# A change to a kernel

A Trainium2 kernel in raw Bass. Each change is traced through the code before it is run; then its result is given, and at the end why.

## The inputs

The reference program's inputs, by name, type and shape:

~~~text
x: float32 [3125, 128]
src: int32 [100000]
dst: int32 [100000]
edge_type_200: int32 [100000]
L0_gnn_rel_embed: float32 [200, 128]
L0_gnn_W_r1: float32 [128, 128]
L0_gnn_W_sl1: float32 [128, 128]
L0_gnn_W_el1: float32 [128, 128]
L0_gnn_W_r2: float32 [128, 128]
L0_gnn_W_sl2: float32 [128, 128]
L0_gnn_W_el2: float32 [128, 128]
L1_gnn_Wqk: float32 [128, 128]
L1_gnn_bqk: float32 [128]
L1_gnn_Wv: float32 [128, 128]
L1_gnn_bv: float32 [128]
L1_gnn_Wo: float32 [128, 128]
L1_gnn_bo: float32 [128]
L1_gnn_gamma: float32 [128]
L1_gnn_beta: float32 [128]
~~~

## The kernel

This version passes the check below. Parts that the changes do not touch are left out, as marked.

~~~python
from contextlib import ExitStack
import numpy as np
import concourse.bass as bass
from concourse import mybir
F32 = mybir.dt.float32
F16 = mybir.dt.float16
BF16 = mybir.dt.bfloat16
I32 = mybir.dt.int32
ALU = mybir.AluOpType
ACT = mybir.ActivationFunctionType
AX = mybir.AxisListType
N = 3125
E = 100000
D = 128
RELS = 200
NP = 125
NB = N // NP
TILES = E // NP
RH = 2
RL = RELS // RH
PL = NB + RH
GT = 4
GROUPS = TILES // GT
# ... lines 24 to 26 left out
WG = 39
HA = 13
HBK = NB - HA
ER = 100
EB = TILES // ER
EPS = 1e-5
# ... lines 33 to 39 left out
def build_counts(nc, ctx, T, src, dst, rel, x, parts_dram):
    counts, work = T["counts"], T["work"]
# ... lines 42 to 50 left out
    at = 0
# ... lines 52 to 67 left out
    ones = view(work, at, ER, NP, F32)
# ... lines 69 to 78 left out
    one_over, eps, power, zero = (stat[:, k:k + 1] for k in range(4, 8))
# ... lines 80 to 83 left out
    at = 0
# ... lines 85 to 95 left out
    base = view(work, 4 * EB * ER + 64, NP, GROUPS, F32)
# ... lines 97 to 117 left out
    with nc.Block() as block:
# ... lines 119 to 134 left out
        def _(pe):
            pe.wait_ge(consts, 5)
            for a, out in enumerate((pe_dst, pe_src, pe_rel)):
                pe.wait_ge(as_float, a + 1)
                for b in range(EB):
                    k, c = divmod(b, EB // 2)
                    last = pe.transpose(out[0:NP, k, c * ER:(c + 1) * ER], edges_f[:, a, b, :], ident[0:ER, 0:ER])
                last.then_inc(turned, 1)
            pe.wait_ge(diag_done, 1)
            for b in range(EB):
                k, c = divmod(b, EB // 2)
                last = pe.matmul(pe_min[0:NP, k, c * ER:(c + 1) * ER], ones[:, :], diag[:, b, :], start=True, stop=True)
# ... lines 147 to 202 left out
    with nc.Block() as block:
        @block.vector
        def _(dve):
            with dve.Fori(0, BATCHES // 2) as it:
                for hb in range(2):
# ... lines 208 to 214 left out
                    last = None
                    for out, key, n in ((m, key_m, NB * W), (r, key_r, RH * WG)):
                        last = dve.tensor_tensor(out.rearrange("p t (c two) -> p t c two", two=2),
# ... lines 218 to 221 left out
        def _(pool):
# ... lines 223 to 226 left out
            with pool.Fori(0, NB) as j:
# ... lines 228 to 248 left out
                ins = pool.tensor_tensor(stat[:, 1:2], stat[:, 1:2], one_over, ALU.mult)
# ... lines 250 to 258 left out
                pool.tensor_tensor(split[:, 2, :], x_in, split[:, 1, :], ALU.subtract).then_inc(norm_mid, 1)
                pool.wait_ge(norm_mid, j * 2 + 2)
                pool.dma_start(parts_dram[bass.ds(j * NP, NP), :], split.rearrange("p s f -> p (s f)")).then_inc(parts_out, 16)
                pool.wait_ge(parts_out, j * 16 + 16)
        @block.tensor
        def _(pe):
            regs = [[pe.alloc_register(f"place{g}_{k}") for k in range(1 + GT)] for g in range(4)]
            with pe.Fori(0, BATCHES // 2) as it:
                pe.reg_load([x for y in regs for x in y], places[0:1, bass.ds(it * 4 + 1, 4), :])
                for hb in range(2):
                    lo, m, r = ring[hb]
                    pe.wait_ge(ring_ready, it * 2 + (hb + 1))
                    for g in range(2):
# ... lines 272 to 278 left out
                        for t in range(GT):
# ... lines 280 to 282 left out
                            pe.matmul(win[0][:, :, bass.ds(d0, W)], lo[:, k, 0, :],
                                      m[:, k, 0:HA * W].rearrange("p (h d) -> p h d", d=W), start=s, stop=False, skip_group_check=True)
                            pe.matmul(win[1][:, :, bass.ds(d0, W)], lo[:, k, 0, :],
                                      m[:, k, HA * W:].rearrange("p (h d) -> p h d", d=W), start=s, stop=False, skip_group_check=True)
                            last = pe.matmul(c[:, 0:RH * WG], lo[:, k, 1, :], r[:, k, :], start=s, stop=False)
                        if g:
                            last.then_inc(ring_free, 1)
                        for w, put, done, h0, h1 in ((win[0], put_a, sum_a, 0, HA), (win[1], put_b, sum_b, HA, NB), (win[2], put_r, sum_r, NB, PL)):
                            pe.wait_ge(put, grp)
                            pe.matmul(w, ident_h[:, :], counts[:, h0:h1, bass.ds(at0, WG)], start=False, stop=True,
                                      skip_group_check=w is not win[2]).then_inc(done, 1)
        @block.scalar
        def _(act):
            regs = [act.alloc_register(f"start{g}") for g in range(8)]
            with act.Fori(0, GROUPS // 8) as it:
                for g in range(8):
                    act.reg_load(regs[g], places[0:1, bass.ds(it * 8 + (g + 1), 1), 0:1])
                    at0 = act.snap(regs[g], donate=True, min_val=0, max_val=N - WG)
                    for p, n, put, done, h0, h1 in ((banks[g % 2][0], HA, put_a, sum_a, 0, HA), (banks[g % 2][1], HBK, put_b, sum_b, HA, NB),
                                                    (banks[g % 2][2], RH, put_r, sum_r, NB, PL)):
                        act.wait_ge(done, it * 8 + (g + 1))
                        act.copy(counts[:, h0:h1, bass.ds(at0, WG)],
# ... lines 305 to 307 left out
def check_counts(nc, ctx, T, src, dst, rel, parts_dram, rel_embed, w_r, w_sl, w_el):
    counts, work, small = T["counts"], T["work"], T["small"]
# ... lines 310 to 313 left out
    norm, iso, some = small[:, 0, :], small[:, 1, :], small[:, 2, :]
    at = PARTS_B
    def place(rows, cols, dt, size):
# ... lines 317 to 319 left out
        assert at <= PARTS_B + HN_B
# ... lines 321 to 330 left out
    ps_deg = local.enter_context(nc.psum_tensor("c_deg", [128, 512], F32))
# ... lines 332 to 334 left out
    ones_set, deg_done, deg_step, root_done, bad_ready, bad_sum, flagged = (
        sem(n) for n in ("ones_set", "deg_done", "deg_step", "root_done", "bad_ready", "bad_sum", "flagged"))
# ... lines 337 to 339 left out
    with nc.Block() as block:
# ... lines 341 to 357 left out
        def _(pool):
# ... lines 359 to 361 left out
            with pool.If_ne(flag, 0):
                pool.iota(ramp_i, pattern=[[1, NP]], base=0, channel_multiplier=0).then_inc(ramp_set, 1)
        def degrees(pe, done):
            for j in range(NB):
                for h in range(RH):
                    last = pe.matmul(ps_deg[0:NP, j:j + 1], counts[0:RL, NB + h, j * NP:(j + 1) * NP], ones_h, start=h == 0, stop=h == RH - 1)
            last.then_inc(done, 1)
        @block.tensor
        def _(pe):
            pe.wait_ge(ones_set, 2)
# ... lines 372 to 391 left out
        def norms(dve):
            dve.tensor_scalar(iso, ps_deg[0:NP, 0:NB], 0.0, None, ALU.is_equal).then_inc(deg_step, 1)
            dve.tensor_scalar(some, ps_deg[0:NP, 0:NB], 0.0, None, ALU.is_gt).then_inc(deg_step, 1)
            dve.tensor_scalar(norm, ps_deg[0:NP, 0:NB], 1.0, None, ALU.max).then_inc(deg_step, 1)
        @block.scalar
        def _(act):
            act.wait_ge(deg_step, 3)
            act.activation(norm, norm, ACT.Sqrt).then_inc(root_done, 1)
# ... lines 400 to 402 left out
            with act.If_ne(flag, 0):
                act.wait_ge(deg_step, 7)
                act.activation(norm, norm, ACT.Sqrt).then_inc(root_done, 1)
        @block.vector
        def _(dve):
            dve.memset(one, 1.0).then_inc(ones_set, 1)
            dve.memset(ones_h, 1.0).then_inc(ones_set, 1)
            dve.wait_ge(deg_done, 1)
            norms(dve)
            dve.tensor_reduce(top, ps_deg[0:NP, 0:NB], AX.X, ALU.max).then_inc(ones_set, 1)
            dve.wait_ge(ones_set, 3)
            dve.scalar_tensor_tensor(bad, top, float(MOST), T["outside"][:, :], ALU.is_ge, ALU.add).then_inc(bad_ready, 1)
            dve.wait_ge(root_done, 1)
# ... lines 416 to 419 left out
            for s in range(3):
                dve.tensor_copy(rel_parts[:, :, s, :], rel_f).then_inc(rel_step, 1)
                dve.wait_ge(rel_step, 2 * s + 1)
                dve.tensor_tensor(rel_f, rel_f, rel_parts[:, :, s, :], ALU.subtract).then_inc(rel_step, 1)
# ... lines 424 to 427 left out
            with dve.If_ne(flag, 0):
# ... lines 429 to 436 left out
                for p0, p1, keys, rows in PLANES:
                    with dve.Fori(p0, p1) as j:
                        with dve.Fori(0, NB) as c:
                            with dve.Fori(1, TILES + 1) as t:
                                dve.wait_ge(used, (j * NB + c) * TILES + t)
                                dve.tensor_tensor(hot_l, ramp, keys[:, bass.ds(t - 1, 1)].broadcast_to([NP, NP]), ALU.is_equal)
                                dve.tensor_tensor(hot_r, ramp, dest[:, bass.ds(t - 1, 1)].broadcast_to([NP, NP]), ALU.is_equal).then_inc(hot, 1)
                            dve.wait_ge(block_sum, j * NB + c + 1)
                            dve.tensor_copy(counts[0:rows, bass.ds(j, 1), bass.ds(c * NP, NP)].rearrange("p o d -> p (o d)"),
                                            ps_cnt[0:rows, 0:NP]).then_inc(block_out, 1)
                            dve.tensor_scalar(dest, dest, float(-NP), None, ALU.add).then_inc(again, 1)
                            dve.wait_ge(again, 2 * j + (j * NB + c) + 1)
                        dve.tensor_scalar(dest, dest, float(N), None, ALU.add).then_inc(again, 1)
                        dve.tensor_scalar(keys, keys, float(-rows), None, ALU.add).then_inc(again, 1)
# ... lines 451 to 453 left out
                dve.wait_ge(root_done, 2)
                dve.reciprocal(norm, norm).then_inc(deg_step, 1)
    local.close()
def places_of_layers(work):
    at = 0
    found = {}
    def place(name, rows, cols, dt, size):
# ... lines 461 to 463 left out
        assert at <= WORK
# ... lines 465 to 477 left out
LB = 2
PARTS_B = NB * 3 * D * 2
HN_B = NB * D * 4
def message_layer(nc, ctx, T, layer, w_r, w_sl, w_el, aux):
    counts, work, small, ident, ident_h = T["counts"], T["work"], T["small"], T["ident"], T["ident_h"]
# ... lines 483 to 489 left out
    at = P1["end"]
    def place(rows, cols, dt, size):
# ... lines 492 to 494 left out
        assert at <= WORK
# ... lines 496 to 499 left out
    if last_layer:
# ... lines 501 to 504 left out
        bn = place(NP, LB * 6, F32, 4).rearrange("p (b k) -> p b k", k=6)
        mv = place(NP, LB * 2, F32, 4).rearrange("p (b k) -> p b k", k=2)
        rstd = place(NP, LB, F32, 4)
        mark = place(1, 1, F32, 4)
        power = place(NP, 1, F32, 4)
        power_set = sem("power_set")
        qk_t = hn
    norm, iso, some = small[:, 0, :], small[:, 1, :], small[:, 2, :]
# ... lines 513 to 515 left out
    ps_h, ps_g, ps_s, ps_a = ps("ps_h", [128, 512]), ps("ps_g", [128, 512]), ps("ps_s", [128, 512]), ps("ps_a", [128, 512])
    ps_x, ps_q = ps("ps_x", [128, 512]), ps("ps_q", [128, 512])
    self_v = ps_s[0:NP, :].rearrange("p (b k f) -> p b k f", b=LB, k=2)
# ... lines 519 to 523 left out
    self_done, agg_done, el_out, step, chunk_done = sem("self_done"), sem("agg_done"), sem("el_out"), sem("step"), sem("chunk_done")
    x_in, x2_ready, x2_out, h3_ready, h3_out = sem("x_in"), sem("x2_ready"), sem("x2_out"), sem("h3_ready"), sem("h3_out")
    var_done, root_done, h3_turned, h3_t_out, qk_done, qk_out = (sem(n) for n in ("var_done", "root_done", "h3_turned", "h3_t_out", "qk_done", "qk_out"))
    FULL = NB // LB
    with nc.Block() as block:
        @block.sync
        def _(sp):
            if last_layer:
# ... lines 532 to 536 left out
                def chunk(c, nb):
                    known = isinstance(c, int)
                    at, before, this = (v if known else sp.snap(v) for v in (c * (LB * NP), c * 16, c + 1))
                    rows = lambda v: v[bass.ds(at, nb * NP), :].rearrange("(b p) f -> p b f", p=NP)
                    if not known or c > 0:
                        sp.wait_ge(h3_out, before)
                        sp.wait_ge(h3_turned, c)
                    sp.dma_start(xc[:, 0:nb, :], rows(aux["x"])).then_inc(x_in, 16)
                    sp.wait_ge(x2_ready, this)
                    sp.dma_start(rows(aux["x2"]), tmp[:, 0:nb, :]).then_inc(x2_out, 16)
                    sp.wait_ge(h3_ready, this)
                    sp.dma_start(rows(aux["h3"]), xc[:, 0:nb, :]).then_inc(h3_out, 16)
                chunk(0, LB)
                with sp.Fori(1, FULL) as c:
                    chunk(c, LB)
                chunk(FULL, NB - FULL * LB)
# ... lines 553 to 555 left out
        def _(pool):
            if last_layer:
                def root(c, nb):
                    pool.wait_ge(var_done, c + 1)
                    pool.tensor_tensor(rstd[:, 0:nb], mv[:, 0:nb, 1], power.broadcast_to([NP, nb]), ALU.pow).then_inc(root_done, 1)
                pool.memset(power, -0.5).then_inc(power_set, 1)
                pool.wait_ge(power_set, 1)
                root(0, LB)
                with pool.Fori(1, FULL) as c:
                    root(c, LB)
                root(FULL, NB - FULL * LB)
        @block.tensor
        def _(pe):
            def own(c, nb):
                for b in range(nb):
                    for s in range(3):
                        if isinstance(c, int):
                            lhs = parts[:, c * LB + b, s, :]
                        else:
                            lhs = parts[:, bass.ds(c * LB + b, 1), s, :].rearrange("p o f -> p (o f)")
                        last = pe.matmul(ps_h[:, b * NP:(b + 1) * NP], lhs, ident_h[0:NP, 0:NP], start=s == 0, stop=s == 2)
                last.then_inc(turned, 1)
            def sums(c, nb, first=False):
                cols = bass.ds(c * (LB * NP), nb * NP)
                for j in range(NB):
                    if first and j % 5 == 0:
                        (pe.wait_ge(parts_ready, 2 * (j // 5) + 2) if last_layer else pe.wait_ge(parts_in[j // 5], 16))
                    for s in range(3):
                        pe.matmul(ps_g[:, 0:nb * NP], parts[:, j, s, :], counts[0:NP, j, cols], start=j == 0 and s == 0, stop=False)
                for h in range(RH):
                    for s in range(3):
                        last = pe.matmul(ps_g[:, 0:nb * NP], rel_parts[:, h, s, :], counts[0:RL, NB + h, cols], start=False, stop=h == RH - 1 and s == 2)
                last.then_inc(summed, 1)
            def h3_turn(c, nb):
                pe.wait_ge(h3_ready, c + 1)
                for b in range(nb):
                    last = pe.transpose(ps_x[:, b * NP:(b + 1) * NP], xc[:, b, :], ident[0:NP, 0:NP])
                last.then_inc(h3_turned, 1)
            def weigh(c, nb, first=False):
# ... lines 595 to 599 left out
                for b in range(nb):
                    last = pe.matmul(self_v[:, b, :, :].rearrange("p k f -> p (k f)"), h_t[:, b * NP:(b + 1) * NP], ws, start=True, stop=True)
                last.then_inc(self_done, 1)
                pe.wait_ge(summed_out, c + 1)
                for b in range(nb):
                    last = pe.matmul(agg_v[:, b, :], agg_t[:, b * NP:(b + 1) * NP], wr, start=True, stop=True)
                last.then_inc(agg_done, 1)
# ... lines 607 to 634 left out
        def _(act):
            if last_layer:
                for i in range(5):
                    v = slice(5 * i, 5 * i + 5)
                    act.copy(parts[:, v, 0, :], hn_n[:, v, :]).then_inc(rounded, 1)
                    act.wait_ge(parts_ready, 2 * i + 1)
                    act.copy(parts[:, v, 1, :], hn_n[:, v, :]).then_inc(rounded, 1)
            def chunk(c, nb):
                act.wait_ge(turned, c + 1)
                act.copy(h_t[:, 0:nb * NP], ps_h[:, 0:nb * NP]).then_inc(turned_out, 1)
                act.wait_ge(summed, c + 1)
                act.copy(agg_t[:, 0:nb * NP], ps_g[:, 0:nb * NP]).then_inc(summed_out, 1)
                if last_layer and not (isinstance(c, int) and c == 0):
                    late(c - 1, LB)
                act.wait_ge(self_done, c + 1)
                for b in range(nb):
                    at = (c * LB + b)
                    act.mul(tmp[:, b, :], self_v[:, b, 1, :], iso[:, bass.ds(at, 1)]).then_inc(el_out, 1)
            def late(c, nb):
                act.wait_ge(h3_turned, c + 1)
                act.copy(h3_t[:, 0:nb * NP], ps_x[:, 0:nb * NP]).then_inc(h3_t_out, 1)
            def rows(c, nb):
                act.wait_ge(qk_done, c + 1)
                act.activation(qk_t[:, bass.ds(c * (LB * NP), nb * NP)], ps_q[:, 0:nb * NP], ACT.Identity, bias=bqk).then_inc(qk_out, 1)
            if last_layer:
                act.wait_ge(wts, 16 * 5)
            chunk(0, LB)
            with act.Fori(1, FULL) as c:
                chunk(c, LB)
                if last_layer:
                    rows(c - 1, LB)
            chunk(FULL, NB - FULL * LB)
# ... lines 667 to 671 left out
        def _(dve):
            if last_layer:
                for i in range(5):
                    v = slice(5 * i, 5 * i + 5)
                    dve.wait_ge(rounded, 2 * i + 1)
                    dve.tensor_tensor(hn_n[:, v, :], hn_n[:, v, :], parts[:, v, 0, :], ALU.subtract).then_inc(parts_ready, 1)
                    dve.wait_ge(rounded, 2 * i + 2)
                    dve.tensor_tensor(parts[:, v, 2, :], hn_n[:, v, :], parts[:, v, 1, :], ALU.subtract).then_inc(parts_ready, 1)
            def chunk(c, nb, per):
                done = [0]
                def link(ins):
                    done[0] += 1
                    ins.then_inc(step, 1)
                    dve.wait_ge(step, c * per + done[0])
                dve.wait_ge(el_out, c * LB + nb)
                for b in range(nb):
                    dve.scalar_tensor_tensor(tmp[:, b, :], self_v[:, b, 0, :], some[:, bass.ds(c * LB + b, 1)], tmp[:, b, :], ALU.mult, ALU.add)\
                       .then_inc(step, 1)
                    done[0] += 1
                dve.wait_ge(agg_done, c + 1)
                dve.wait_ge(step, c * per + done[0])
                for b in range(nb):
                    ins = dve.scalar_tensor_tensor(tmp[:, b, :], agg_v[:, b, :], norm[:, bass.ds(c * LB + b, 1)], tmp[:, b, :], ALU.mult, ALU.add)
                    done[0] += 1
                    ins.then_inc(step, 1)
                dve.wait_ge(step, c * per + done[0])
                t = tmp[:, 0:nb, :]
                if not last_layer:
                    dve.scalar_tensor_tensor(hn_n[:, bass.ds(c * LB, nb), :], t, SLOPE, t, ALU.mult, ALU.max).then_inc(chunk_done, 1)
                    return
                xv = xc[:, 0:nb, :]
                link(dve.scalar_tensor_tensor(t, t, SLOPE, t, ALU.mult, ALU.max))
                dve.wait_ge(x_in, c * 16 + 16)
                dve.tensor_tensor(t, t, xv, ALU.add).then_inc(x2_ready, 1)
                dve.wait_ge(x2_ready, c + 1)
                for b in range(nb):
                    ins = dve.bn_stats(bn[:, b, :], tmp[:, b, :])
                    done[0] += 1
                    ins.then_inc(step, 1)
                dve.wait_ge(step, c * per + done[0])
                dve.tensor_copy(mark, bn[0:1, 0, 0:1])
                for b in range(nb):
                    ins = dve.bn_aggr(mv[:, b, :], bn[:, b, :])
                    done[0] += 1
                    ins.then_inc(step, 1)
                dve.wait_ge(step, c * per + done[0])
                dve.tensor_scalar(mv[:, 0:nb, 1], mv[:, 0:nb, 1], EPS, None, ALU.add).then_inc(var_done, 1)
                dve.wait_ge(root_done, c + 1)
                for b in range(nb):
                    link(dve.tensor_scalar(xc[:, b, :], tmp[:, b, :], mv[:, b, 0:1], rstd[:, b:b + 1], ALU.subtract, ALU.mult))
                dve.tensor_scalar(xv, xv, 0.0, None, ALU.max).then_inc(h3_ready, 1)
                dve.wait_ge(x2_out, c * 16 + 16)
                dve.memset(rstd[0:1, 0:1], 1.0).then_inc(chunk_done, 1)
            per = 2 * LB + (1 + 3 * LB if last_layer else 0)
            chunk(0, LB, per)
            with dve.Fori(1, FULL) as c:
                chunk(c, LB, per)
            chunk(FULL, NB - FULL * LB, per)
    local.close()
AB = 4
CLIP = 5.0
def attention(nc, ctx, T, wv, bv, wo, bo, gamma, beta, x2, h3d, out):
    counts, work, small = T["counts"], T["work"], T["small"]
    def sem(name):
        return ctx.enter_context(nc.semaphore("a_" + name))
    at = 0
    def place(rows, cols):
        nonlocal at
        v = view(work, at, rows, cols, F32)
        at += cols * 4
        assert at <= WORK
        return v
    WIDE = AB * NP
    h3 = place(NP, NB * D).rearrange("p (j f) -> p j f", f=D)
    pbuf = [place(NP, WIDE) for _ in range(3)]
    ones, zero, power = place(NP, 1), place(NP, 1), place(NP, 1)
    bv_c = place(D, 1)
    inv = place(NP, AB)
    bn = place(NP, 2 * 6).rearrange("p (b k) -> p b k", k=6)
    mv = place(NP, 2 * 2).rearrange("p (b k) -> p b k", k=2)
    rstd = place(NP, 2)
    mark = place(1, 1)
    assert at <= PARTS_B
    at = PARTS_B
    qk_t = place(D, N)
    acc = place(NP, WIDE)
    hv = place(D, WIDE)
    y = place(NP, 2 * D).rearrange("p (b f) -> p b f", f=D)
    xr = place(NP, 2 * D).rearrange("p (b f) -> p b f", f=D)
    bo_b, gamma_b, beta_b, bvo = (place(NP, D) for _ in range(4))
    wv_s, wo_s = place(D, D), place(D, D)
    some = small[:, 2, :]
    local = ExitStack()
    def ps(name):
        return local.enter_context(nc.psum_tensor("a_" + name, [128, 512], F32))
    ps_s = [ps(f"ps_s{i}") for i in range(4)]
    ps_o, ps_v, ps_f, ps_n = ps("ps_o"), ps("ps_v"), ps("ps_f"), ps("ps_n")
    scores, clipped, exped, p_ready, pv_done, acc_done = (sem(n) for n in ("scores", "clipped", "exped", "p_ready", "pv_done", "acc_done"))
    loaded, h3_in, ones_set, bvb, bvo_done, bvo_out = (sem(n) for n in ("loaded", "h3_in", "ones_set", "bvb", "bvo_done", "bvo_out"))
    n_done, hv_out, v_done, v_out, f_done, inv_step, step = (sem(n) for n in ("n_done", "hv_out", "v_done", "v_out", "f_done", "inv_step", "step"))
# ... lines 772 to 777 stand in the diff
        return [(h, min(2, nb - 2 * h)) for h in range((nb + 1) // 2)]
    with nc.Block() as block:
        @block.sync
        def _(sp):
            sp.dma_start(h3, h3d.rearrange("(j p) f -> p j f", p=NP)).then_inc(h3_in, 16)
            for s, v in ((wv_s, wv), (wo_s, wo), (bv_c, bv.rearrange("(p o) -> p o", o=1)), (bo_b, bc(bo)), (gamma_b, bc(gamma)), (beta_b, bc(beta))):
                sp.dma_start(s, v).then_inc(loaded, 16)
            def ends(c, nb):
                for h, n in pairs(nb):
                    known = isinstance(c, int)
                    at, q, this = (v if known else sp.snap(v) for v in (c * WIDE + 2 * h * NP, c * 2 + h, c * 2 + (h + 1)))
                    rows = lambda v: v[bass.ds(at, n * NP), :].rearrange("(b p) f -> p b f", p=NP)
                    if not (known and q == 0):
                        sp.wait_ge(y_ready, q)
                    sp.dma_start(xr[:, 0:n, :], rows(x2)).then_inc(xr_in, 16)
                    sp.wait_ge(y_ready, this)
                    sp.dma_start(rows(out), y[:, 0:n, :]).then_inc(y_out, 16)
            ends(0, AB)
            with sp.Fori(1, FULL) as c:
                ends(c, AB)
            ends(FULL, NB - FULL * AB)
            sp.wait_ge(y_out, 16 * (2 * FULL + 1))
        @block.tensor
        def _(pe):
            def score(c, nb, j):
                last = pe.matmul(ps_s[j % 4][0:NP, 0:nb * NP], qk_t[:, j * NP:(j + 1) * NP], qk_t[:, bass.ds(c * WIDE, nb * NP)],
                                 start=True, stop=True)
                last.then_inc(scores, 1)
# ... lines 806 to 811 stand in the diff
                        last = pe.matmul(ps_n[0:NP, b:b + 1], acc[:, b * NP:(b + 1) * NP], ones, start=True, stop=True)
                    last.then_inc(n_done, 1)
                    pe.wait_ge(hv_out, c)
                for j in range(NB):
                    if j + 3 < NB:
# ... lines 817 to 826 stand in the diff
            def final(c, nb):
                pe.wait_ge(v_out, c + 1)
# ... lines 829 to 849 stand in the diff
                pool.wait_ge(var_done, c * 2 + (h + 1))
                pool.tensor_tensor(rstd[:, 0:n], mv[:, 0:n, 1], power.broadcast_to([NP, n]), ALU.pow).then_inc(root_done, 1)
# ... lines 852 to 858 stand in the diff
                    a = acc[:, 0:nb * NP]
                    if j == 0:
                        if not isinstance(c, int) or c > 0:
                            pool.wait_ge(n_done, c)
                        pool.tensor_tensor(a, p, zero.broadcast_to([NP, nb * NP]), ALU.add).then_inc(acc_done, 1)
                    else:
                        pool.wait_ge(acc_done, c * NB + j)
                        pool.tensor_tensor(a, a, p, ALU.add).then_inc(acc_done, 1)
            pool.memset(zero, 0.0).then_inc(zero_set, 1)
            pool.memset(power, -0.5).then_inc(zero_set, 1)
            pool.wait_ge(zero_set, 2)
# ... lines 870 to 879 stand in the diff
                act.wait_ge(pv_done, (c + 1) * NB)
                act.copy(hv[:, 0:nb * NP], ps_o[:, 0:nb * NP]).then_inc(hv_out, 1)
            def projected(c, nb):
                act.wait_ge(v_done, c + 1)
                act.copy(hv[:, 0:nb * NP], ps_v[:, 0:nb * NP]).then_inc(v_out, 1)
            def chunk(c, nb, prev):
                for j in range(NB):
                    act.wait_ge(clipped, c * NB + (j + 1))
                    s = ps_s[j % 4][0:NP, 0:nb * NP]
                    act.activation(s, s, ACT.Exp, scale=float(D) ** -0.5).then_inc(exped, 1)
# ... lines 890 to 909 stand in the diff
                dve.tensor_scalar(s, s, CLIP * float(D) ** 0.5, -CLIP * float(D) ** 0.5, ALU.min, ALU.max).then_inc(clipped, 1)
            def weigh(c, nb, j):
                dve.wait_ge(exped, c * NB + (j + 1))
                if not (isinstance(c, int) and c == 0 and j < 3):
                    dve.wait_ge(pv_done, c * NB + (j - 2 if j else 0))
                    dve.wait_ge(acc_done, c * NB + (j - 2 if j else 0))
                dve.tensor_tensor(pbuf[j % 3][:, 0:nb * NP], ps_s[j % 4][0:NP, 0:nb * NP], counts[0:NP, j, bass.ds(c * WIDE, nb * NP)],
                                  ALU.mult).then_inc(p_ready, 1)
            def begin(c, nb):
                dve.wait_ge(n_done, c + 1)
                dve.tensor_scalar(inv[:, 0:nb], ps_n[0:NP, 0:nb], 1e-30, None, ALU.max).then_inc(inv_step, 1)
                dve.wait_ge(inv_step, c * 2 + 1)
# ... lines 922 to 1000 stand in the diff
    x2 = nc.dram_tensor("x_after_messages", (N, D), F32).ap()
    h3 = nc.dram_tensor("h_attention", (N, D), F32).ap()
    with ExitStack() as ctx:
        def sb(name, shape, dt):
            return ctx.enter_context(nc.sbuf_tensor(name, shape, dt))
        flat = sb("counts", [128, PL * N + PL * N % 2], F16)
        T = {"counts_flat": flat, "counts": flat[:, 0:PL * N].rearrange("p (h d) -> p h d", d=N),
             "work": sb("work", [128, WORK // 4], F32), "ident": sb("ident", [128, 128], F32),
             "ident_h": sb("ident_h", [128, 128], F16), "small": sb("small", [NP, 3, NB], F32), "outside": sb("outside", [NP, 1], F32),
             "flag": sb("flag", [1, 1], I32)}
        build_counts(nc, ctx, T, src, dst, rel, x, parts_dram)
        T["wts1"] = ctx.enter_context(nc.semaphore("weights1_in"))
        T["rel_step1"] = ctx.enter_context(nc.semaphore("rel_step"))
        T["parts_in"] = [ctx.enter_context(nc.semaphore(f"parts_in{i}")) for i in range(5)]
        check_counts(nc, ctx, T, src, dst, rel, parts_dram, rel_embed, w_r1, w_sl1, w_el1)
        message_layer(nc, ctx, T, 1, None, None, None, {})
        message_layer(nc, ctx, T, 2, w_r2, w_sl2, w_el2, {"x": x, "x2": x2, "h3": h3, "wqk": wqk, "bqk": bqk})
        attention(nc, ctx, T, wv, bv, wo, bo, gamma, beta, x2, h3, out)
_INS = ["x", "src", "dst", "edge_type_200", "L0_gnn_rel_embed", "L0_gnn_W_r1", "L0_gnn_W_sl1", "L0_gnn_W_el1", "L0_gnn_W_r2", "L0_gnn_W_sl2",
        "L0_gnn_W_el2", "L1_gnn_Wqk", "L1_gnn_bqk", "L1_gnn_Wv", "L1_gnn_bv", "L1_gnn_Wo", "L1_gnn_bo", "L1_gnn_gamma", "L1_gnn_beta"]
def kernel(**inputs):
    import concourse.bacc as bacc
    from concourse.bass_utils import run_bass_kernel_spmd
    nc = bacc.Bacc("TRN2", target_bir_lowering=False, num_devices=1)
    arrays, args = {}, []
    for name in _INS:
        a = np.ascontiguousarray(inputs[name])
        arrays[f"in_{name}"] = a
        args.append(nc.dram_tensor(f"in_{name}", a.shape, mybir.dt.from_np(a.dtype), kind="ExternalInput").ap())
    args.append(nc.dram_tensor("out_0", (N, D), F32, kind="ExternalOutput").ap())
    program(nc, *args)
    r = run_bass_kernel_spmd(nc, [arrays], core_ids=[0])
    return r.results[0]["out_0"]
~~~

## The check

Each version is built for the chip and then run in the instruction-level simulator with its race detector on. The run must end, and the outputs must be finite and agree with the reference within bounds. A version can fail by a data race, a semaphore race, a deadlock, NaN or inf, wrong values, a read of memory that it has not written, or a refusal by the build. The simulator fills memory that was never written with NaN and refuses most reads of bytes that still belong to an earlier tile.

## Change 1, to the kernel above

~~~diff
--- before.py
+++ after.py
@@ -772,6 +772,9 @@
     zero_set = sem("zero_set")
     var_done, root_done, xr_in, y_ready, y_out = (sem(n) for n in ("var_done", "root_done", "xr_in", "y_ready", "y_out"))
     FULL = NB // AB
+    UNITS = (NB + AB - 1) // AB
+    assert NB - FULL * AB == 1
+    FIRST = (4, 15)
     def bc(v):
         return v.rearrange("(o f) -> o f", o=1).broadcast_to([NP, D])
     def pairs(nb):
@@ -806,6 +809,8 @@
             def chunk(c, nb, prev):
                 for j in range(3):
                     score(c, nb, j)
+                if not prev:
+                    pe.wait_ge(h3_in, 16)
                 if prev:
                     pe.wait_ge(acc_done, c * NB)
                     for b in range(prev):
@@ -817,10 +822,13 @@
                         score(c, nb, j + 3)
                     pe.wait_ge(p_ready, c * NB + (j + 1))
                     pe.matmul(ps_o[:, 0:nb * NP], h3[:, j, :], pbuf[j % 3][:, 0:nb * NP], start=j == 0, stop=j == NB - 1).then_inc(pv_done, 1)
-                    if prev and j == 2:
+                    if prev and j == 1:
                         project(c - 1, prev)
-                    if prev and j == 5:
+                    if prev and j == 3:
                         final(c - 1, prev)
+                    if not prev and j == 6:
+                        pe.wait_ge(bvb, 1)
+                        pe.matmul(ps_f[0:NP, 0:D], hv[:, 0:NP], wo_s, start=True, stop=True).then_inc(bvo_done, 1)
             def project(c, nb):
                 pe.wait_ge(hv_out, c + 1)
                 pe.matmul(ps_v[:, 0:nb * NP], wv_s, hv[:, 0:nb * NP], start=True, stop=True).then_inc(v_done, 1)
@@ -829,21 +837,41 @@
                 for b in range(nb):
                     last = pe.matmul(ps_f[0:NP, b * D:(b + 1) * D], hv[:, b * NP:(b + 1) * NP], wo_s, start=True, stop=True)
                 last.then_inc(f_done, 1)
-            pe.wait_ge(bvb, 1)
-            pe.matmul(ps_f[0:NP, 0:D], hv[:, 0:NP], wo_s, start=True, stop=True).then_inc(bvo_done, 1)
-            pe.wait_ge(h3_in, 16)
-            pe.wait_ge(ones_set, 1)
             chunk(0, AB, 0)
             with pe.Fori(1, FULL) as c:
                 chunk(c, AB, AB)
-            rest = NB - FULL * AB
-            chunk(FULL, rest, AB)
-            pe.wait_ge(acc_done, (FULL + 1) * NB)
-            for b in range(rest):
+            def wide_scores(u):
+                js = range(u * AB, min(u * AB + AB, NB))
+                for i, j in enumerate(js):
+                    last = pe.matmul(ps_s[u % 4][0:NP, i * NP:(i + 1) * NP], qk_t[:, j * NP:(j + 1) * NP], qk_t[:, FULL * WIDE:], start=True, stop=True)
+                last.then_inc(scores, 1)
+            for u in range(3):
+                wide_scores(u)
+            pe.wait_ge(acc_done, FULL * NB)
+            for b in range(AB):
                 last = pe.matmul(ps_n[0:NP, b:b + 1], acc[:, b * NP:(b + 1) * NP], ones, start=True, stop=True)
             last.then_inc(n_done, 1)
-            project(FULL, rest)
-            final(FULL, rest)
+            pe.wait_ge(hv_out, FULL)
+            for u in range(UNITS):
+                if u + 3 < UNITS:
+                    wide_scores(u + 3)
+                pe.wait_ge(p_ready, FULL * NB + u + 1)
+                js = range(u * AB, min(u * AB + AB, NB))
+                for i, j in enumerate(js):
+                    last = pe.matmul(ps_o[:, 0:NP], h3[:, j, :], pbuf[u % 3][:, i * NP:(i + 1) * NP], start=j == 0, stop=j == NB - 1)
+                last.then_inc(pv_done, 1)
+                if u == 1:
+                    project(FULL - 1, AB)
+                if u == 3:
+                    final(FULL - 1, AB)
+            pe.wait_ge(acc_done, FULL * NB + UNITS)
+            pe.wait_ge(inv_step, 2 * FULL - 1)
+            for b in range(AB):
+                last = pe.matmul(ps_n[0:NP, 0:1], acc[:, b * NP:(b + 1) * NP], ones, start=b == 0, stop=b == AB - 1)
+            last.then_inc(n_done, 1)
+            project(FULL, 1)
+            pe.wait_ge(y_ready, 2 * FULL)
+            final(FULL, 1)
         @block.gpsimd
         def _(pool):
             def root(c, h, n):
@@ -852,7 +880,7 @@
             def chunk(c, nb, prev):
                 for j in range(NB):
                     for h, n in pairs(prev):
-                        if j == 11 + 7 * h:
+                        if j == FIRST[h] + 5:
                             root(c - 1, h, n)
                     pool.wait_ge(p_ready, c * NB + (j + 1))
                     p = pbuf[j % 3][:, 0:nb * NP]
@@ -870,10 +898,19 @@
             chunk(0, AB, 0)
             with pool.Fori(1, FULL) as c:
                 chunk(c, AB, AB)
-            rest = NB - FULL * AB
-            chunk(FULL, rest, AB)
-            for h, n in pairs(rest):
-                root(FULL, h, n)
+            for u in range(UNITS):
+                n = min(AB, NB - u * AB) * NP
+                pool.wait_ge(p_ready, FULL * NB + u + 1)
+                if u == 0:
+                    pool.wait_ge(n_done, FULL)
+                    pool.tensor_tensor(acc, pbuf[0], zero.broadcast_to([NP, WIDE]), ALU.add).then_inc(acc_done, 1)
+                else:
+                    pool.wait_ge(acc_done, FULL * NB + u)
+                    pool.tensor_tensor(acc[:, 0:n], acc[:, 0:n], pbuf[u % 3][:, 0:n], ALU.add).then_inc(acc_done, 1)
+                if u == UNITS - 2:
+                    root(FULL - 1, 0, 2)
+            root(FULL - 1, 1, 2)
+            root(FULL, 0, 1)
         @block.scalar
         def _(act):
             def take(c, nb):
@@ -890,20 +927,29 @@
                     if prev:
                         if j == 0:
                             take(c - 1, prev)
-                        if j == 4:
+                        if j == 2:
                             projected(c - 1, prev)
-            act.wait_ge(bvo_done, 1)
-            act.copy(bvo, ps_f[0:NP, 0:D]).then_inc(bvo_out, 1)
+                    elif j == 8:
+                        act.wait_ge(bvo_done, 1)
+                        act.copy(bvo, ps_f[0:NP, 0:D]).then_inc(bvo_out, 1)
             chunk(0, AB, 0)
             with act.Fori(1, FULL) as c:
                 chunk(c, AB, AB)
-            rest = NB - FULL * AB
-            chunk(FULL, rest, AB)
-            take(FULL, rest)
-            projected(FULL, rest)
+            for u in range(UNITS):
+                act.wait_ge(clipped, FULL * NB + u + 1)
+                s = ps_s[u % 4][0:NP, 0:min(AB, NB - u * AB) * NP]
+                act.activation(s, s, ACT.Exp, scale=float(D) ** -0.5).then_inc(exped, 1)
+                if u == 0:
+                    take(FULL - 1, AB)
+                if u == 2:
+                    projected(FULL - 1, AB)
+            act.wait_ge(pv_done, FULL * NB + UNITS)
+            act.copy(hv[:, 0:NP], ps_o[:, 0:NP]).then_inc(hv_out, 1)
+            projected(FULL, 1)
         @block.vector
         def _(dve):
-            PER = 2 + 2 + 1 + 2 + 2 + 2 + 1 + 1
+            COUNTS = (2, 2, 1, 2, 2, 2, 1, 1)
+            PER = sum(COUNTS)
             def clip(c, nb, j):
                 dve.wait_ge(scores, c * NB + (j + 1))
                 s = ps_s[j % 4][0:NP, 0:nb * NP]
@@ -922,79 +968,102 @@
                 dve.reciprocal(inv[:, 0:nb], inv[:, 0:nb]).then_inc(inv_step, 1)
                 dve.wait_ge(inv_step, c * 2 + 2)
                 dve.wait_ge(f_done, c + 1)
-            def counted(c, h):
-                done = [0]
-                def tick(ins):
-                    done[0] += 1
-                    ins.then_inc(step, 1)
-                def join():
-                    dve.wait_ge(step, (c * 2 + h) * PER + done[0])
-                return done, tick, join
-            def stats(c, h, n):
-                done, tick, join = counted(c, h)
-                if not (isinstance(c, int) and c == 0 and h == 0):
-                    dve.wait_ge(y_out, (c * 2 + h) * 16)
+            def ending(c, h, n, part):
+                q = c * 2 + h
                 at = c * AB + 2 * h
-                for b in range(n):
-                    tick(dve.scalar_tensor_tensor(y[:, b, :], ps_f[0:NP, (2 * h + b) * D:(2 * h + b + 1) * D], inv[:, 2 * h + b:2 * h + b + 1],
-                                                  h3[:, bass.ds(at + b, 1), :].rearrange("p o f -> p (o f)"), ALU.mult, ALU.add))
-                join()
-                for b in range(n):
-                    tick(dve.scalar_tensor_tensor(y[:, b, :], bvo, some[:, bass.ds(at + b, 1)], y[:, b, :], ALU.mult, ALU.add))
-                join()
-                tick(dve.tensor_tensor(y[:, 0:n, :], y[:, 0:n, :], bo_b[:, None, :].broadcast_to([NP, n, D]), ALU.add))
-                join()
-                for b in range(n):
-                    tick(dve.bn_stats(bn[:, b, :], y[:, b, :]))
-                join()
-                dve.tensor_copy(mark, bn[0:1, 0, 0:1])
-                for b in range(n):
-                    tick(dve.bn_aggr(mv[:, b, :], bn[:, b, :]))
-                join()
-                dve.tensor_scalar(mv[:, 0:n, 1], mv[:, 0:n, 1], EPS, None, ALU.add).then_inc(var_done, 1)
-                return done[0]
-            def finish(c, h, n, base):
-                done, tick, join = counted(c, h)
-                done[0] = base
-                dve.wait_ge(root_done, c * 2 + (h + 1))
-                for b in range(n):
-                    tick(dve.tensor_scalar(y[:, b, :], y[:, b, :], mv[:, b, 0:1], rstd[:, b:b + 1], ALU.subtract, ALU.mult))
-                join()
-                tick(dve.tensor_tensor(y[:, 0:n, :], y[:, 0:n, :], gamma_b[:, None, :].broadcast_to([NP, n, D]), ALU.mult))
-                join()
-                tick(dve.tensor_tensor(y[:, 0:n, :], y[:, 0:n, :], beta_b[:, None, :].broadcast_to([NP, n, D]), ALU.add))
-                join()
-                dve.wait_ge(xr_in, (c * 2 + h) * 16 + 16)
-                dve.tensor_tensor(y[:, 0:n, :], y[:, 0:n, :], xr[:, 0:n, :], ALU.add).then_inc(y_ready, 1)
+                v = y[:, 0:n, :]
+                def parts_done():
+                    dve.wait_ge(step, q * PER + sum(n if k == 2 else 1 for k in COUNTS[:part]))
+                if part == 0:
+                    if not (isinstance(c, int) and c == 0 and h == 0):
+                        dve.wait_ge(y_out, q * 16)
+                    for b in range(n):
+                        dve.scalar_tensor_tensor(y[:, b, :], ps_f[0:NP, (2 * h + b) * D:(2 * h + b + 1) * D], inv[:, 2 * h + b:2 * h + b + 1],
+                                                 h3[:, bass.ds(at + b, 1), :].rearrange("p o f -> p (o f)"), ALU.mult, ALU.add).then_inc(step, 1)
+                if part == 1:
+                    parts_done()
+                    for b in range(n):
+                        dve.scalar_tensor_tensor(y[:, b, :], bvo, some[:, bass.ds(at + b, 1)], y[:, b, :], ALU.mult, ALU.add).then_inc(step, 1)
+                if part == 2:
+                    parts_done()
+                    dve.tensor_tensor(v, v, bo_b[:, None, :].broadcast_to([NP, n, D]), ALU.add).then_inc(step, 1)
+                if part == 3:
+                    parts_done()
+                    for b in range(n):
+                        dve.bn_stats(bn[:, b, :], y[:, b, :]).then_inc(step, 1)
+                if part == 4:
+                    parts_done()
+                    dve.tensor_copy(mark, bn[0:1, 0, 0:1])
+                    for b in range(n):
+                        dve.bn_aggr(mv[:, b, :], bn[:, b, :]).then_inc(step, 1)
+                    dve.wait_ge(step, q * PER + sum(n if k == 2 else 1 for k in COUNTS[:part + 1]))
+                    dve.tensor_scalar(mv[:, 0:n, 1], mv[:, 0:n, 1], EPS, None, ALU.add).then_inc(var_done, 1)
+                if part == 5:
+                    dve.wait_ge(root_done, q + 1)
+                    for b in range(n):
+                        dve.tensor_scalar(y[:, b, :], y[:, b, :], mv[:, b, 0:1], rstd[:, b:b + 1], ALU.subtract, ALU.mult).then_inc(step, 1)
+                if part == 6:
+                    parts_done()
+                    dve.tensor_tensor(v, v, gamma_b[:, None, :].broadcast_to([NP, n, D]), ALU.mult).then_inc(step, 1)
+                if part == 7:
+                    parts_done()
+                    dve.tensor_tensor(v, v, beta_b[:, None, :].broadcast_to([NP, n, D]), ALU.add).then_inc(step, 1)
+                if part == 8:
+                    parts_done()
+                    dve.wait_ge(xr_in, q * 16 + 16)
+                    dve.tensor_tensor(v, v, xr[:, 0:n, :], ALU.add).then_inc(y_ready, 1)
             def chunk(c, nb, prev):
                 clip(c, nb, 0)
                 clip(c, nb, 1)
-                base = 0
                 for j in range(NB):
                     if j + 2 < NB:
                         clip(c, nb, j + 2)
                     weigh(c, nb, j)
                     if prev:
+                        if j == FIRST[0]:
+                            begin(c - 1, prev)
                         for h, n in pairs(prev):
-                            if j == 9 + 7 * h:
-                                if h == 0:
-                                    begin(c - 1, prev)
-                                base = stats(c - 1, h, n)
-                            if j == 12 + 7 * h:
-                                finish(c - 1, h, n, base)
+                            if FIRST[h] <= j < FIRST[h] + 5:
+                                ending(c - 1, h, n, j - FIRST[h])
+                            if FIRST[h] + 6 <= j < FIRST[h] + 10:
+                                ending(c - 1, h, n, j - FIRST[h] - 1)
+                    elif j == 4:
+                        dve.wait_ge(loaded, 16 * 6)
+                        dve.tensor_copy(hv[:, 0:NP], bv_c.broadcast_to([D, NP])).then_inc(bvb, 1)
+                    elif j == 10:
+                        dve.wait_ge(bvo_out, 1)
             dve.memset(ones, 1.0).then_inc(ones_set, 1)
-            dve.wait_ge(loaded, 16 * 6)
-            dve.tensor_copy(hv[:, 0:NP], bv_c.broadcast_to([D, NP])).then_inc(bvb, 1)
-            dve.wait_ge(bvo_out, 1)
             chunk(0, AB, 0)
             with dve.Fori(1, FULL) as c:
                 chunk(c, AB, AB)
-            rest = NB - FULL * AB
-            chunk(FULL, rest, AB)
-            for h, n in pairs(rest):
-                if h == 0:
-                    begin(FULL, rest)
-                finish(FULL, h, n, stats(FULL, h, n))
+            def wide_clip(u):
+                dve.wait_ge(scores, FULL * NB + u + 1)
+                s = ps_s[u % 4][0:NP, 0:min(AB, NB - u * AB) * NP]
+                dve.tensor_scalar(s, s, CLIP * float(D) ** 0.5, -CLIP * float(D) ** 0.5, ALU.min, ALU.max).then_inc(clipped, 1)
+            wide_clip(0)
+            wide_clip(1)
+            for u in range(UNITS):
+                if u + 2 < UNITS:
+                    wide_clip(u + 2)
+                n = min(AB, NB - u * AB)
+                before = FULL * NB + max(u - 2, 0)
+                dve.wait_ge(exped, FULL * NB + u + 1)
+                dve.wait_ge(pv_done, before)
+                dve.wait_ge(acc_done, before)
+                dve.tensor_tensor(pbuf[u % 3][:, 0:n * NP].rearrange("p (j d) -> p j d", d=NP),
+                                  ps_s[u % 4][0:NP, 0:n * NP].rearrange("p (j d) -> p j d", d=NP),
+                                  counts[0:NP, u * AB:u * AB + n, FULL * WIDE:], ALU.mult).then_inc(p_ready, 1)
+                if u == UNITS - 3:
+                    begin(FULL - 1, AB)
+                    for part in range(5):
+                        ending(FULL - 1, 0, 2, part)
+            for part in range(5, 9):
+                ending(FULL - 1, 0, 2, part)
+            for part in range(9):
+                ending(FULL - 1, 1, 2, part)
+            begin(FULL, 1)
+            for part in range(9):
+                ending(FULL, 0, 1, part)
     local.close()
 def program(nc, x, src, dst, rel, rel_embed, w_r1, w_sl1, w_el1, w_r2, w_sl2, w_el2, wqk, bqk, wv, bv, wo, bo, gamma, beta, out):
     parts_dram = nc.dram_tensor("h_parts", (N, 3 * D), BF16).ap()
~~~

### Trace

1. Hunks in order.
- Constants: NB=25, AB=4, so FULL=6, UNITS=7, and the assert computes 25-24=1. FIRST=(4,15).
- PE chunk: the `h3_in` wait moves into chunk 0. `project` moves to j==1 and `final` to j==3. The bvo matmul (`hv`, `wo_s`, `ps_f`) moves to chunk 0, j==6.
- PE head and tail: the `ones_set` wait goes. The last destination block runs as 7 units over `ps_s`, `ps_o`, `ps_n`, with added waits on `inv_step` and `y_ready`.
- Pool: `root` at j==9 and j==20, plus a unit tail on `acc`.
- Act: `projected` at j==2, bvo copy at chunk 0 j==8, unit tail.
- DVE: `stats`/`finish` become `ending` parts 0..8 spread over j. The `bvb` copy goes to j==4, the `bvo_out` wait to j==10, and a unit tail is added.

2. Does PE read `ones` too early without its wait? The first read is at the head of chunk 1, after `pe.wait_ge(acc_done, c * NB)`. Pool's `acc_done` follows `p_ready`, incremented by DVE multiplies queued behind `dve.memset(ones, 1.0)`. ScalarE and VectorE queues are strict FIFO in the Trainium skill's PSUM page; completion order on DVE is a further claim. PE also waited on `p_ready` up to 25, each behind many DVE operations. The kernel relies on the same completion order where `hot_l` has no increment and only `hot_r` does. The order holds by that chain.

3. Head loads. PE's first read of `h3` is the ps_o matmul in chunk 0, after `if not prev: pe.wait_ge(h3_in, 16)`. DVE reads `h3` in part 0 during chunk 1, behind `pv_done`, which PE increments after that wait. `loaded` reaches 96 from six DMAs. DVE waits for 96 at j==4, PE takes `bvb` at j==6 before touching `wo_s`, and `wv_s` is first read in chunk 1. Every reader sits behind the full count.

4. Can the bvo chain deadlock? DVE does `bvb` after weigh 4. PE j==6 needs p_ready 7, then bvb. Act j==8 waits `bvo_done` after exp 8; DVE weigh 6 needs only exped 7, so PE reaches j==6. DVE waits `bvo_out` at j==10, after weigh 10, which needs exped 11; Act passes j==8 without anything from DVE j==10. No cycle.

5. Does later work overwrite `hv` or `ps_f` too early? `take(0)` in chunk 1 follows Act's own `bvo_done` wait. `final(0)` at chunk 1 j==3 follows p_ready 29, given by DVE after its `bvo_out` wait. Both are ordered.

6. Middle chunk c=3. PE issues scores 0..2, waits acc_done 75, increments n_done to 3, waits hv_out 3. Act exp 0 then `take(2)` needs pv_done 75, present. PE j==1 projects (v_done 3); Act j==2 copies; PE j==3 waits v_out 3 and increments f_done to 3. Act's exp 3 comes after `projected`, whose v_done came from j==1, so p_ready for j==3 is reachable. DVE begins at j==4 with n_done 3 and f_done 3. The old `ps_f` readers (q=3 part 0, chunk 2 j==15) precede p_ready 79, which PE waited for.

7. `ending` by j: h=0 takes parts 0..4 at j=4..8, then 5..8 at j=10..13. h=1 takes parts 0..4 at 15..19, then 5..8 at 21..24. Nothing is skipped or doubled. Pool root at j==9 waits for var_done from DVE j==8, whose weigh needs acc_done c*25+6 only; Pool has made 9. Root at j==20 needs DVE j==19, whose weigh needs +17. No cycle.

8. Counts on `step`: PER=2+2+1+2+2+2+1+1=13. For q=5, part 1 waits 67, part 2 waits 69, part 3 waits 70, part 4 waits 72 then 74, part 6 waits 76, part 7 77, part 8 78. Actual increments give exactly these. Part 5 has no step wait, but part 4 waited for bn_aggr and `root_done` orders the variance and rstd. For q=12, n=1: the base is 12*13=156 and each part adds one, matching `sum(n if k == 2 else 1 ...)`.

9. Could mv, bn or y be overwritten while read? Before h=1 rewrites `mv`, DVE has waited root_done for h=0, so Pool's read is finished. Part 0 waits `y_out` q*16 before rewriting y, so one output DMA at most is outstanding and the full 16 cannot be filled by another. `xr` is reloaded only after `y_ready`, incremented by its reader.

10. Tail scores. Unit u writes bank u%4, 4*125=500 columns (2000 bytes, inside 2 KiB); unit 6 writes 125. Each matmul has start and stop on its own columns, so clearing written bits harms no open group. Units 0..2 follow p_ready 150. Inside the loop, `wide_scores(u + 3)` reuses bank (u-1)%4 after p_ready 150+u. For u=0, bank 3 was chunk 5's j=23. Fine.

11. Tail `pbuf`: u=0,1,2 wait pv_done and acc_done 150; u=3 waits 151, releasing slot 0; u=6 waits 154, unit 3's release. The counts slice `[0:NP, u*4:u*4+n, 3000:]` is [125,n,125], matching both rearranged operands; one input is PSUM and one SBUF, which the two-PSUM limit allows.

12. Sums. `acc` block i holds units' planes 4u+i; unit 6 adds only columns 0:125. Four matmuls into `ps_n[0:NP, 0:1]` with start at b==0 add the blocks. ps_o takes j=0..24 in order into 125 columns, start at j==0, stop at 24. The mathematics is the full sum, only reassociated for the normaliser.

13. Tail `acc` and `ps_n`. Pool overwrites acc after n_done 6: five increments from chunks 1..5 plus the first tail one. The final ps_n write waits `inv_step` 11; begin(5)'s reader of ps_n is increment 11. That wait closes the hazard across engines.

14. Tail progress. Act u=0 takes, PE u=1 projects, Act u=2 copies, PE u=3 finals. DVE at u=4 begins with n_done 6, f_done 6, and runs parts 0..4. `wide_clip(6)` needs PE's scores at u=3, issued before PE waits for that unit. Pool after u=5 waits var_done 11, already due from u=4, and then does u=6. DVE u=6 needs acc_done 154. No cycle.

15. Last block. Act waits pv_done 157, after PE's final(5) read hv, then hv_out 7. PE projects, v_done 7; Act v_out 7. Does final(6) overwrite ps_f while q=11 part 0 reads it? `pe.wait_ge(y_ready, 2 * FULL)` is 12, reached only after q=11 part 8. DVE gets there using Pool root(5,1) and SP, none needing final(6). Then f_done 7, begin(6) with n_done 7 and inv_step 13, 14; root_done 13 serves q=12. SP ends at y_out 208, 13 stores.

16. `ps_v` is rewritten by project(6) after PE waited v_out 6. The lines inside `chunk` of Act and Pool outside the diff are printed closely enough; no left-out line decides anything here.

17. The riskiest new access is final(6) writing `ps_f` while q=11 is being finished, closed by the y_ready 12 wait; next is `ones` without its own wait, closed through p_ready and acc_done. No fault was found, so the forecast is a pass.

Verdict before the run: it passes the check (chance of passing: 88 in 100).

### Result

The version passed the check.

## Why change 1 passed

A near version failed with a data race:

~~~text
PsumBankConflict: PSUM bank conflict (core 0): PE WRITE(a_ps_n) and the earlier DVE READ(a_ps_n) both use PSUM bank 7, partitions 0-31, and nothing orders them: the earlier instruction is DVE instruction #1112 and engine PE is only synchronized with DVE instructions through #1111.
[cut]
~~~

From that version to this one:

~~~diff
--- before.py
+++ after.py
@@ -866,4 +866,5 @@
                     final(FULL - 1, AB)
             pe.wait_ge(acc_done, FULL * NB + UNITS)
+            pe.wait_ge(inv_step, 2 * FULL - 1)
             for b in range(AB):
                 last = pe.matmul(ps_n[0:NP, 0:1], acc[:, b * NP:(b + 1) * NP], ones, start=b == 0, stop=b == AB - 1)
@@ -907,6 +908,7 @@
                     pool.wait_ge(acc_done, FULL * NB + u)
                     pool.tensor_tensor(acc[:, 0:n], acc[:, 0:n], pbuf[u % 3][:, 0:n], ALU.add).then_inc(acc_done, 1)
-            for h in range(2):
-                root(FULL - 1, h, 2)
+                if u == UNITS - 2:
+                    root(FULL - 1, 0, 2)
+            root(FULL - 1, 1, 2)
             root(FULL, 0, 1)
         @block.scalar
@@ -1052,8 +1054,12 @@
                                   ps_s[u % 4][0:NP, 0:n * NP].rearrange("p (j d) -> p j d", d=NP),
                                   counts[0:NP, u * AB:u * AB + n, FULL * WIDE:], ALU.mult).then_inc(p_ready, 1)
-            begin(FULL - 1, AB)
-            for h in range(2):
-                for part in range(9):
-                    ending(FULL - 1, h, 2, part)
+                if u == UNITS - 3:
+                    begin(FULL - 1, AB)
+                    for part in range(5):
+                        ending(FULL - 1, 0, 2, part)
+            for part in range(5, 9):
+                ending(FULL - 1, 0, 2, part)
+            for part in range(9):
+                ending(FULL - 1, 1, 2, part)
             begin(FULL, 1)
             for part in range(9):
~~~

The easiest place to break was bank `a_ps_n`. In the tail PE rewrites `ps_n[0:NP, 0:1]` with the last block's sum, while `begin(FULL - 1, AB)` on DVE still has to read the previous sums with `dve.tensor_scalar(inv[:, 0:nb], ps_n[0:NP, 0:nb], ...)`.

In the near version `begin` stood after the unit loop. PE's `acc_done` wait of 157 reached back through Pool only to the last `p_ready` multiply, which precedes `begin`. That multiply is likely DVE #1111 and the read #1112, matching "only synchronized with DVE instructions through #1111".

This version adds `pe.wait_ge(inv_step, 2 * FULL - 1)`. `begin(5)` raises `inv_step` to 11 by the very instruction that reads `ps_n`, so PE's write follows it.

`begin` also moved to `u == UNITS - 3`, u=4. DVE itself waits for `inv_step` 11 there before its multiplies of units 5 and 6, so the `acc_done` 157 chain now covers the read too. Either edit seems sufficient; neither was run alone.

The conflict rule in this run comes from the message: two engines on one bank and partitions 0-31 with no order. The Trainium skill's PSUM page likewise calls such an overlap by bank and quadrant a hardware error.

The trace in hindsight. Step 13 decided it: it found the `ps_n` rewrite, named `begin(5)`'s read as `inv_step` increment 11, and closed it with the new wait. It did not note the second protection, `begin` standing before the last two multiplies. Step 17 ranked `final(6)` on `ps_f` as riskier, whereas the near version broke on `ps_n`. Recounting 67 to 78 in step 8, 151 and 154 in step 11, 157 in step 15 and 208 for 13 stores gives the same values. The pass supports, for the simulator, the order for `ones` in step 2 and the absence of a cycle in steps 4, 7 and 14.

To carry over. When a loop's last trip is rewritten and a one-bank PSUM result is produced again in the tail, find the previous result's reader on the other engine and check that the writer's waits reach that instruction, not merely the one queued before it.
